# Row gathers queued until their buffer slot is free, and the softmax of a middle super-group spread over the logits of two quads

A Trainium2 kernel in Tile, reviewed for correctness before it was run.

## The reference

~~~python
import numpy as np
import jax
import jax.numpy as jnp
def _softmax(x, axis=-1):
    return jax.nn.softmax(x, axis=axis)
def _gelu(x):
    return jax.nn.gelu(x, approximate=True)
def _silu(x):
    return jax.nn.silu(x)
def _sigmoid(x):
    return jax.nn.sigmoid(x)
def _layernorm(x, axis=-1, eps=1e-05):
    m = jnp.mean(x, axis=axis, keepdims=True)
    v = jnp.var(x, axis=axis, keepdims=True)
    return (x - m) / jnp.sqrt(v + eps)
def _scatter_add(tgt, idx, src, axis=0):
    return tgt.at[idx].add(src)
def _segment_sum(src, seg, n):
    return jax.ops.segment_sum(src, seg, n)
kernel_name = 'mk_gnn_preln_d1_gnn_r8_851e41'
def setup_inputs(seed: int=0):
    np.random.seed(seed)
    _w = jnp.asarray
    def _rec_inputs():
        import jax
        import jax.numpy as jnp
        _gk = jax.random.key(seed)
        x = -0.000202 + 1 * jax.random.normal(jax.random.fold_in(_gk, 1), (12500, 128), jnp.float32)
        src = jax.random.randint(jax.random.fold_in(_gk, 2), (200000,), 0, 12500, jnp.int32)
        dst = jnp.minimum((12500 * jax.random.uniform(jax.random.fold_in(_gk, 3), (200000,)) ** 2.0).astype(jnp.int32), 99999)
        _o = jnp.argsort(dst, stable=True)
        src = src[_o]
        dst = dst[_o]
        edge_attr_64 = 0.000155561 + 1.00019 * jax.random.normal(jax.random.fold_in(_gk, 11), (200000, 64), jnp.float32)
        return (x, src, dst, edge_attr_64)
    x, src, dst, edge_attr_64 = _rec_inputs()
    def _L0_gnn_setup():
        import jax, jax.numpy as jnp
        import numpy as np
        N_NODES, N_EDGES = (6250, 75000)
        NODE_DIM, EDGE_DIM = (128, 64)
        H, HD = (4, 32)
        key = jax.random.key(seed)
        k = jax.random.split(key, 6)
        node_features = jax.random.normal(k[0], (N_NODES, NODE_DIM), jnp.float32)
        edge_indices = jax.random.randint(k[1], (2, N_EDGES), 0, N_NODES, jnp.int32)
        edge_features = jax.random.normal(k[2], (N_EDGES, EDGE_DIM), jnp.float32)
        W_node = jax.random.normal(k[3], (H * HD, NODE_DIM), jnp.float32) / np.sqrt(NODE_DIM).astype(np.float32)
        W_edge = jax.random.normal(k[4], (H * HD, EDGE_DIM), jnp.float32) / np.sqrt(EDGE_DIM).astype(np.float32)
        a = jax.random.normal(k[5], (H, 3 * HD), jnp.float32)
        return {'node_features': node_features, 'edge_indices': edge_indices, 'edge_features': edge_features, 'W_node': W_node, 'W_edge': W_edge, 'a': a}
    _L0_gnn_all = _L0_gnn_setup()
    _L0_gnn_in = {k: v for k, v in _L0_gnn_all.items() if k in ('W_node', 'W_edge', 'a')}
    del _L0_gnn_all
    return {'x': x, 'src': src, 'dst': dst, 'edge_attr_64': edge_attr_64, 'L0_gnn_W_node': _L0_gnn_in['W_node'], 'L0_gnn_W_edge': _L0_gnn_in['W_edge'], 'L0_gnn_a': _L0_gnn_in['a']}
def reference(x, src, dst, edge_attr_64, L0_gnn_W_node, L0_gnn_W_edge, L0_gnn_a):
    import jax
    import jax.numpy as jnp
    def _L0_gnn_ref(node_features, edge_indices, edge_features, W_node, W_edge, a):
        import jax, jax.numpy as jnp
        import numpy as np
        N_NODES, N_EDGES = (6250, 75000)
        NODE_DIM, EDGE_DIM = (128, 64)
        H, HD = (4, 32)
        num_nodes = node_features.shape[0]
        num_edges = edge_indices.shape[1]
        h = (node_features @ W_node.T).reshape(num_nodes, H, HD)
        e = (edge_features @ W_edge.T).reshape(num_edges, H, HD)
        src, tgt = (edge_indices[0], edge_indices[1])
        h_src = h[src]
        h_tgt = h[tgt]
        att_in = jnp.concatenate([h_src, h_tgt, e], axis=-1)
        att = jnp.sum(att_in * a, axis=-1)
        att = jnp.where(att > 0, att, 0.2 * att)
        m = jnp.maximum(jax.ops.segment_max(att, tgt, num_segments=num_nodes), 0.0)
        ex = jnp.exp(att - m[tgt])
        ones = jnp.ones((num_edges,), node_features.dtype)
        deg = jax.ops.segment_sum(ones, tgt, num_segments=num_nodes)
        denom = jax.ops.segment_sum(ex, tgt, num_segments=num_nodes) + (num_edges - deg)[:, None] * jnp.exp(-m)
        w = ex / denom[tgt]
        h_prime = jax.ops.segment_sum(w[:, :, None] * h_src, tgt, num_segments=num_nodes)
        return h_prime.reshape(num_nodes, H * HD)
    edge_index = jnp.stack([src, dst])
    h = jnp.maximum(_layernorm(x, axis=-1), 0.0)
    x = x + _L0_gnn_ref(h, edge_index, edge_attr_64, L0_gnn_W_node, L0_gnn_W_edge, L0_gnn_a)
    return x
_drawn_inputs = setup_inputs
def setup_inputs(seed=0):
    import zlib
    import numpy as np
    out = dict(_drawn_inputs(seed))
    spreads = {}
    factors = {}
    for name, (base, spread) in spreads.items():
        noise = np.random.default_rng([zlib.crc32(name.encode()), seed]).standard_normal(out[name].shape)
        drawn = base * np.exp(spread * noise) if base else spread * noise
        out[name] = jnp.asarray(drawn.astype(out[name].dtype))
    for name, factor in factors.items():
        out[name] = (out[name] * factor).astype(out[name].dtype)
    return out
~~~

## The kernel before

This version passed the check below.

Parts that the change does not touch are left out, as marked.

~~~python
from contextlib import ExitStack
from itertools import chain, islice
import concourse.bass as bass
import concourse.tile as tile
from concourse import mybir
from concourse.masks import make_identity
from concourse._compat import with_exitstack
F32 = mybir.dt.float32
BF16 = mybir.dt.bfloat16
I32 = mybir.dt.int32
U8 = mybir.dt.uint8
AF = mybir.ActivationFunctionType
OP = mybir.AluOpType
AX = mybir.AxisListType
P = 128
H, HD = 4, 32
HW = HD + 1
D = H * HD
EPS = 1e-5
SLOPE = 0.2
LN2 = 0.6931471805599453
R_CNT, R_SRC, ROW = H * HW, H * HW + 1, H * HW + 5
J = 4
GE = J * P
NE = GE - 1
WIDE, NARROW = 112, 80
QG = 4
SBG = 16
PIECES = 3
SIDE = PIECES * H
NODE_T = 9
AT_ONCE = 4
RAW, MORE = 4, 2
QUADS = 8
PLACES_BY = 2
PAIR = 2 * QG
KH = PIECES * H
OFFSETS, OFF_K, FAR = 10, 4, 255.0
CLASSES = (22, 4, NARROW), (36, 4, WIDE), (75, 2, WIDE), (None, 1, NARROW)
FOLDS, PARTS = 1, 3
SQUARE = 32
TWO = 2
HELD = 3
SETS = max(NODE_T, QG * J)
PAD = 1 << 20
# ... lines 46 to 73 left out
):
    nc = tc.nc
    NT = -(-(N + P) // P)
    NP = NT * P
    G = dst_rows.shape[0]
# ... lines 79 to 81 left out
    consts = ctx.enter_context(tc.tile_pool(name="consts", bufs=1))
    dram = ctx.enter_context(tc.tile_pool(name="dram", bufs=1, space=bass.MemoryType.DRAM))
    table = dram.tile([NP, ROW], F32, name="table")
    side = dram.tile([NP, SIDE], BF16, name="side")
    offset = dram.tile([dst.shape[0] // GE, GE], U8, name="offset")
    ident = consts.tile([P, P], F32, name="ident")
    make_identity(nc, ident)
    eps = consts.tile([P, 1], F32, name="eps")
    nc.vector.memset(eps, EPS)
    part = consts.tile([P, 1], F32, name="part")
    nc.gpsimd.iota(part, pattern=[[0, 1]], base=0, channel_multiplier=1,
                   allow_small_or_imprecise_dtypes=True)
    lane = consts.tile([P, WIDE], F32, name="lane")
    nc.gpsimd.iota(lane, pattern=[[1, WIDE]], base=0, channel_multiplier=0,
                   allow_small_or_imprecise_dtypes=True)
    ones = consts.tile([P, P], F32, name="ones")
    nc.vector.memset(ones, 1.0)
    srci = consts.tile([P, G, J], I32, name="srci")
    slot = consts.tile([P, G, J], F32, name="slot")
    all_windows = node_windows(G)
    W = len(all_windows)
# ... lines 103 to 105 left out
    node_at = consts.tile([P, W], F32, name="node_at")
    is_last = consts.tile([P, G, J], BF16, name="is_last")
    base_row = consts.tile([1, W], I32, name="base_row")
    base_side = consts.tile([1, W], I32, name="base_side")
    thru = consts.tile([1, G], F32, name="thru")
    thru_back = consts.tile([1, G], F32, name="thru_back")
    flag = consts.tile([1, 1], I32, name="flag")
# ... lines 113 to 121 left out
    ga_all = consts.tile([P, QUADS, QG, J, ROW], F32, name="ga")
    GA, GATHERED = {}, set()
    arrived = [tc.alloc_semaphore(f"rows{k}") for k in range(QUADS)]
    landings = {}
    def gather(q, rows, width, lo, hi):
        g0, m = quads[q]
        ga = GA[q] = ga_all[:, q % QUADS]
        for i in range(lo, hi):
# ... lines 130 to 132 left out
            for j in range(n):
# ... lines 134 to 136 left out
                if q >= QUADS:
                    came.then_inc(arrived[q % len(arrived)], 16)
                    tc.no_tile_sem_insts.add(came.ins.name)
                    tc.add_to_no_dep_group(f"rows{q}", came.ins)
                    landings[q] = landings.get(q, 0) + 16
    def held_gather(q, i, rows, width):
        nc.vector.memset(ga_all[0:1, q % QUADS, i, 0, 0:1], 0.0)
        gather(q, rows, width, i, i + 1)
    def together(*steps):
        steps = list(steps)
        while steps:
# ... lines 148 to 159 left out
    with tc.manual_schedule():
        nc.sync.dma_start(srci[:, :g_raw], src_by_edge[:, :g_raw])
        of_head = {}
        for m in sorted({m for _, m in supers}):
            for p in range(-(-m // 2)):
                n = min(2, m - 2 * p) * QG
                to = of_head[m, p] = consts.tile([PAIR * KH, H * m * QG], F32, name=f"of_head{m}_{p}")
# ... lines 167 to 171 left out
        amid = consts.tile([P, 3, (QG + 1) * PAIR * KH - KH], BF16, name="pw")
        nc.vector.memset(amid, 0.0)
        by_pair = consts.tile([P, 2 * (PAIR - 1) * KH + KH], F32, name="by_pair")
        mid = (PAIR - 2) * KH
        nc.vector.memset(by_pair, 0.0)
        two = consts.tile([SBG * H, 2 * SQUARE], F32, name="two")
        nc.vector.memset(two, 0.0)
        into = consts.tile([SQUARE, 4 * SQUARE], F32, name="into")
# ... lines 180 to 189 left out
        wcat = consts.tile([P, ROW], F32, name="wcat")
        heads_of = lambda t: t[:, 0:H * HW].rearrange("p (h w) -> p h w", w=HW)
        wblk = consts.tile([P, 2 * H], F32, name="wblk")
        with tc.tile_pool(name="prep", bufs=1) as prep, tc.tile_pool(
            name="prep_ps", bufs=1, space=bass.MemoryType.PSUM
        ) as prep_ps:
            wn = prep.tile([P, D], F32, name="wn")
            nc.scalar.dma_start(wn, w_node)
            we = prep.tile([P, P], F32, name="we")
            nc.scalar.dma_start(we, w_edge2)
            ab = prep.tile([P, 3, H], F32, name="ab")
# ... lines 201 to 204 left out
            ws_ps = prep_ps.tile([P, 2, H], F32, name="ws_ps")
            nc.tensor.matmul(ws_ps, wn, ab[:, 0:2, :], start=True, stop=True)
            we_ps = prep_ps.tile([P, H], F32, name="we_ps")
# ... lines 208 to 214 left out
        def statistics(pool, rows, T):
            assert nc.vector.BN_STATS_DIM == 6
            stats = pool.tile([P, SETS, 6], F32, name="stats")
# ... lines 218 to 222 left out
            both = pool.tile([P, SETS, 2], F32, name="both")
            nc.vector.tensor_tensor(both[:, :T, :], two[:, :, 0, 1:3], two[:, :, 1, 1:3], op=OP.add)
            apart = pool.tile([P, SETS], F32, name="apart")
# ... lines 226 to 229 left out
            rstd = pool.tile([P, SETS], F32, name="rstd")
            nc.scalar.activation(rstd[:, :T], apart[:, :T], AF.Sqrt, bias=eps, scale=1 / D)
            nc.vector.reciprocal(rstd[:, :T], rstd[:, :T])
            shift = pool.tile([P, SETS], F32, name="shift")
# ... lines 234 to 242 left out
        RAWS = {}
# ... lines 244 to 257 left out
        def converted(q, psum, turn_pool, copy):
# ... lines 259 to 261 left out
            def turned_over(i):
                hT_ps = psum.tile([P, 512], F32, name="acc")
# ... lines 264 to 266 left out
                hT = turn_pool.tile([P, J, P], F32, name="hT_e", bufs=2)
# ... lines 268 to 270 left out
            for i in range(m):
# ... lines 272 to 274 left out
                for k in range(J // 2):
                    row_ps = psum.tile([P, 512], F32, name="acc")
# ... lines 277 to 287 left out
        stay = ctx.enter_context(tc.tile_pool(name="stay", bufs=1))
        raw_pool = ctx.enter_context(tc.tile_pool(name="raw", bufs=2))
        load = ctx.enter_context(tc.tile_pool(name="load", bufs=3))
        EA, DB, PW = {}, {}, {}
        db_all = stay.tile([P, 2, QG, GE], I32, name="db")
        cont = stay.tile([1, G + 1], F32, name="cont")
        def fetch_features(q):
            g0, m = quads[q]
            ea = EA[q] = load.tile([P, QG // 2, GE], F32, name="ea")
# ... lines 297 to 308 left out
        with tc.tile_pool(name="node", bufs=2) as node, tc.tile_pool(
            name="node_ps", bufs=2, space=bass.MemoryType.PSUM
        ) as node_ps, tc.tile_pool(name="index", bufs=1) as index, tc.tile_pool(
            name="index_ps", bufs=1, space=bass.MemoryType.PSUM
        ) as index_ps:
            di = index.tile([P, G, J], I32, name="di")
            ends_i = index.tile([1, 4 * G + 2 * W], I32, name="ends_i")
            first = index.tile([1, W], F32, name="first")
# ... lines 317 to 319 left out
            def indexed():
                own, end = ends_i[:, 0:G], ends_i[:, G:2 * G]
                of_window = index.tile([1, 2, G], F32, name="of_window")
# ... lines 323 to 341 left out
                for k, of in enumerate((of_window[:, 0], of_window[:, 1], first)):
                    w = index_ps.tile([P, 512], F32, name=f"wide{k}")[:, 0:of.shape[1]]
# ... lines 344 to 359 left out
            XT, HN, MV = {}, {}, {}
            tgt = node.tile([P, NT, H], F32, name="tgt", bufs=1)
            def load_nodes(b):
                if b < len(sets):
                    t0, T = sets[b]
                    XT[b] = node.tile([P, NODE_T, D], F32, name="xt", bufs=5)
# ... lines 366 to 369 left out
            def node_scaled(b):
                if b < len(sets):
                    HN[b] = node.tile([P, NODE_T, D], F32, name="hn", bufs=2)
                    yield from scaled(HN[b], XT.pop(b), sets[b][1], *MV.pop(b))
            waiting = []
            def turn_nodes(b, t1, m, row):
                hT_ps = node_ps.tile([P, 512], F32, name="hT_ps")
# ... lines 377 to 379 left out
                hT = node.tile([P, 3, P], F32, name="hT")
                nc.vector.tensor_copy(hT[:, :m, :], hT_ps[:, :m, :])
                waiting.append((b, t1, m, hT, row))
            def node_values():
                b, t1, m, hT, row = waiting.pop(0)
                row_ps = node_ps.tile([P, 512], F32, name="row_ps")
                row_ps = row_ps[:, 0:3 * 160].rearrange("p (t r) -> p t r", r=160)
# ... lines 387 to 395 left out
                nc.vector.memset(row[:, :T, R_CNT:R_CNT + 1], 1.0)
                nc.sync.dma_start(by_tile(table, t0, T), row[:, :T, :])
            def pieces():
                tp = node.tile([P, NT, PIECES, H], BF16, name="tp", bufs=1)
# ... lines 400 to 405 left out
            for b in range(4):
                load_nodes(b)
            together(node_statistics(0))
            together(node_statistics(1), node_scaled(0))
            index_steps = indexed()
            norm_raw = several(1, raw_statistics(raw_pool, 0), raw_scaled(0))
            step, steps = 0, sum(-(-T // 3) for T in sizes) - 9
            for b, (t0, T) in enumerate(sets):
                load_nodes(b + 4)
                if b >= len(sets) - 3 and b - len(sets) + 3 < min(2, nq):
                    for piece in (fetch_features(b - len(sets) + 3)
                                  + fetch_targets(b - len(sets) + 3)):
                        nc.sync.dma_start(*piece)
                row = node.tile([P, NODE_T, ROW], F32, name="row")
                later = node_statistics(b + 2)
                soon = node_scaled(b + 1)
                for t1, m in blocks(T, 3):
                    turn_nodes(b, t1, m, row)
                    if len(waiting) > 1:
                        node_values()
                    next(later, None)
                    next(soon, None)
                    while n_early - len(early) < min(step * n_early // steps + 1, n_early):
                        gather_early()
                    step += 1
                    if 4 <= b < 8:
                        next(index_steps, None)
                    if b >= len(sets) - 5:
                        next(norm_raw, None)
                together(later, soon)
            assert not early
            node_values()
            pieces()
            together(index_steps)
            together(norm_raw)
    with tc.tile_pool(name="work", bufs=2) as work, \
            tc.tile_pool(name="turned", bufs=1) as turned, \
            tc.tile_pool(name="ps", bufs=1, space=bass.MemoryType.PSUM) as ps:
        XW, LG, TG, TP, AT, U, DR = {}, {}, {}, {}, {}, {}, {}
# ... lines 445 to 448 left out
        const_ps = ps.tile([P, 512], F32, name="const_ps")
# ... lines 450 to 456 left out
        tops = consts.tile([1, H, len(supers) + 1], F32, name="tops")
        nc.vector.memset(tops, 0.0)
        stack = turned.tile([P, GE], F32, name="stack", bufs=1)
        nc.vector.memset(stack, 0.0)
        def groups(s):
            q0, m = supers[s]
            g0 = quads[q0][0]
            return g0, quads[q0 + m - 1][0] + quads[q0 + m - 1][1] - g0
        def windows(of, size, w, n):
            return nc.values_load_multi_w_load_instructions(
                of[0:1, w:w + n], engines=[mybir.EngineType.SP], min_val=0, max_val=(N - 1) * size,
                skip_runtime_bounds_check_because="a node's row")[1]
# ... lines 469 to 472 left out
        def issue(*kinds, all_of=False):
            for kind in kinds:
                for _ in range(len(due[kind]) if all_of else min(1, len(due[kind]))):
                    nc.sync.dma_start(*due[kind].pop(0))
        def fetch_windows(q):
            w, n = windows_in[q]
            span = class_of(q)[1]
            pw = PW[q] = amid[:, q % 3]
# ... lines 481 to 483 left out
        ROWS = {}
        inputs = work.tile([P, 4, QG, D], F32, name="inputs", bufs=1)
# ... lines 486 to 488 left out
        def fetch_inputs(q):
            w, n = windows_in[q]
            span = class_of(q)[1]
            xw = XW[q] = inputs[:, q % 4]
            if q >= first_fold:
                at = ROWS[q] = windows(base_row, 4 * D, w, 1)
                due["inputs"].append((as_bytes(xw[1:1 + WIDE, 0:PARTS, :]), nodes_at(x, at[0])))
                return
            at = ROWS[q] = windows(base_row, 4 * D, w, n)
            due["inputs"] += [(as_bytes(xw[1:1 + span, i, :]), rows_at(x, at[i], 4 * D, span))
                              for i in range(n)]
        def fetch(q):
            if q not in EA:
                due["features"] += fetch_features(q)
            fetch_windows(q)
            if q not in GATHERED:
                GATHERED.add(q)
                gather(q, table, ROW, raws(q), quads[q][1])
        def fetch_rows(s):
            g0, m = groups(s)
            dr = DR[s] = turned.tile([SBG * H, NE + 2], I32, name="dr", bufs=2)
            nc.sync.dma_start(dr[0:H * m, :],
                              dst_rows[g0:g0 + m, :].unsqueeze(0).to_broadcast([H, m, NE + 2]))
        def open_logits(q):
            if q == supers[of_quad[q]][0]:
                fetch_rows(of_quad[q])
            if q + 2 < nq:
                fetch(q + 2)
            AT[q] = work.tile([P, QG, GE], BF16, name="at")
        def targets(q, i):
# ... lines 519 to 525 left out
            if q >= OFFSETS:
                return
            at = windows_in[q][0] + i // k
            if i < quads[q][1]:
                place = node_ps[:, at:at + 1]
# ... lines 531 to 533 left out
        def place_of(q):
            q0, m = supers[of_quad[q]]
            pair, half = divmod(q - q0, 2)
            return pair, half, half == 1 or q == q0 + m - 1, min(2, m - 2 * pair) * QG * KH
        def logits(q, i):
            if i >= quads[q][1]:
                return
            ea, at = EA[q], AT[q]
            pair, half, full, n = place_of(q)
# ... lines 543 to 553 left out
        def keep_logits(q):
            pair, half, full, n = place_of(q)
            if full and q in LG:
                tg = turned.tile([PAIR * KH, GE], F32, name="tg")
                TG[of_quad[q]] = tg, n, pair
                nc.scalar.copy(tg[:n], LG.pop(q)[:n])
        def select(s):
            if s not in TG:
                return
            tg, n, p = TG.pop(s)
            if not p:
                TP[s] = ps.tile([P, GE], F32, name="t_ps")
            nc.tensor.matmul(TP[s][:groups(s)[1] * H], of_head[supers[s][1], p][:n], tg[:n],
                             start=p == 0, stop=False, skip_group_check=True)
        def add_sources(q):
# ... lines 569 to 572 left out
            if s not in U:
                U[s] = turned.tile([P, J, SBG * H], F32, name="U", bufs=2)
            u = U[s][:, :, 0:sm * H].rearrange("p j (h g) -> p g j h", h=H)[:, g0 - s0:g0 - s0 + m]
            if q >= QUADS:
                nc.scalar.wait_ge(arrived[q % len(arrived)],
                                  sum(landings[a] for a in range(QUADS, q + 1)
                                      if a % len(arrived) == q % len(arrived)))
            taken = nc.scalar.copy(u, GA[q][:, :m, :, R_SRC:R_SRC + H])
            if q >= QUADS:
                tc.declare_no_dep(taken.ins, group=f"rows{q}",
                                  reason="a semaphore counts the gathers of this quad")
# ... lines 584 to 586 left out
        class acc_pool:
            @staticmethod
            def tile(shape, dtype, name):
                return ps.tile(shape, dtype, name=name, bufs=3)
        XS, XE = {}, {}
        KP = {}
        def keeps(s):
            R = groups(s)[1] * H
            dr = DR.pop(s)
            earlier = dr[:R, 0:NE + 1]
            if 0 < s < len(supers) - 1:
                before_ps = acc_pool.tile([P, GE], F32, name="acc")
                nc.scalar.copy(before_ps[:R], earlier)
                earlier = before_ps[:R]
            kp = KP[s] = turned.tile([SBG * H, GE + 1], F32, name="kp")
            nc.vector.tensor_tensor(kp[:R, 1:GE + 1], dr[:R, 1:NE + 2], earlier,
                                    op=OP.is_equal)
        def softmax(s):
            g0, m = groups(s)
            R = m * H
            kp = KP.pop(s)
            same, same_next = kp[:R, 1:GE], kp[:R, 2:GE + 1]
            if s == len(supers) - 1:
                yield
            flush()
            u = U.pop(s)
            select(s)
            t_ps = TP.pop(s)
            for j in range(J):
                nc.tensor.matmul(t_ps[:R, j * P:(j + 1) * P], u[:, j, :R], ident,
                                 start=False, stop=j == J - 1, skip_group_check=True)
            low = turned.tile([P, NE], F32, name="low")
            nc.scalar.mul(low[:R], t_ps[:R, 1:GE], SLOPE)
            yield
            att = t_ps[:R, 1:GE]
            nc.vector.tensor_tensor(att, att, low[:R], op=OP.max)
            final = s == len(supers) - 1
            if not final:
                nc.scalar.copy(low[:R], att)
# ... lines 626 to 634 left out
            ex_ps = ps.tile([P, J * P], F32, name="ex_ps", bufs=2)
# ... lines 636 to 641 left out
            def place(t, k, h):
                at = k * 2 * SQUARE + h * m if cut else (
                    h * m // SQUARE * 2 * SQUARE + k * SQUARE + h * m % SQUARE)
                return t[0:1, at:at + m]
            for rows, at_two, at_row in squares:
                nc.vector.transpose(rows_ps[:, at_row], two[rows, at_two])
            yield
            ends = turned.tile([1, 2, H, SBG + 1], F32, name="ends")
# ... lines 650 to 659 left out
            for k in range(2):
                if m * H <= SQUARE or cut:
                    at = k * 2 * SQUARE if cut else k * SQUARE
                    nc.vector.tensor_copy(into[0:1, at:at + R].rearrange("o (h g) -> o h g", h=H),
# ... lines 664 to 668 left out
            col = turned.tile([SBG * H, 2 * SQUARE], F32, name="col")
# ... lines 670 to 672 left out
            fac = turned.tile([1, H], F32, name="fac", bufs=2)
# ... lines 674 to 693 left out
            if s >= len(supers) - 2:
                XE[s] = turned.tile([P, J, SBG * H], F32, name="xe", bufs=2)
                nc.scalar.copy(XE[s][:, :, 0:R], ex_t)
            xs = turned.tile([P, J, SBG * (H + 1)], F32, name="xs", bufs=2)
# ... lines 698 to 703 left out
        def complete(window=True, all_due=False):
            state["step"] += 1
            division = None
            if divisions and "hold" not in state and (
                    all_due or divisions[0][-1] is None or divisions[0][-1] + 2 <= state["step"]):
                division = divisions.pop(0)
            if begun and window:
                complete_window(*begun.pop())
            if division:
                divide(*division)
        def carry(q, i, ga, hot, acc, fc, stop):
            if not quads[q][0] + i:
                return
            if class_of(q)[0] == 1:
                carried_in(q, i, ga, fc)
            nc.tensor.matmul(acc, hot[:, i, 0, 0:acc.shape[0]], ga[:, i, 0, :], start=False,
                             stop=stop, skip_group_check=class_of(q)[0] == 2)
        def carried_in(q, i, ga, fc):
            if not quads[q][0] + i:
                return
            before = state["before"]
            into = ga[0:1, i, 0, 0:R_CNT + 1]
# ... lines 726 to 736 left out
        def summed(q, i, pt, acc, bank):
            k, span = class_of(q)
            state["before"] = acc
            if k > 1:
                n = QG // k
                if i < QG - 1:
                    return
                den = work.tile([P, 2, H], F32, name="den_of")
                both = bank[:1 + span, 0:n * ROW].rearrange("p (n r) -> p n r", r=ROW)
                nc.scalar.activation(den[:1 + span, 0:n], both[:, :, R_SRC:R_SRC + H], AF.Exp,
                                     scale=-1.0)
                divisions.append((q, None, den[:1 + span, 0:n], n, bank[:1 + span], state["step"]))
                return
            nc.scalar.copy(pt[:1 + span, i, :], acc)
            parts = (2,) if first_fold - 2 <= q < first_fold else ()
            if i + 1 in parts or i == windows_in[q][1] - 1:
                lo = max([at for at in parts if at <= i], default=0)
                den = work.tile([P, QG, H], F32, name="den", bufs=4)
                nc.scalar.activation(den[:1 + span, lo:i + 1, :],
                                     pt[:1 + span, lo:i + 1, R_SRC:R_SRC + H], AF.Exp, scale=-1.0)
                divisions.append((q, pt, den, lo, i + 1, None))
        HOT, RES = {}, {}
        hot_all = work.tile([P, 3, QG, J, 1 + WIDE], F32, name="hot", bufs=1)
        def marks(q):
            g0, m = quads[q]
            hot = hot_all[:, q % 3]
            nc.scalar.copy(hot[:, :m, :, 0], is_last[:, g0:g0 + m, :])
            return hot
        def mark(q, i, hot):
            span = class_of(q)[1]
# ... lines 767 to 781 left out
        READY, RESTED, AHEAD = {}, set(), set()
        def beside_rows(q):
            g0, m = quads[q]
            s = of_quad[q]
            s0, sm = groups(s)
            beside = XS[s][1][:, :, 0:sm * (H + 1)].rearrange("p j (h g) -> p g j h", g=sm)
            nc.scalar.copy(GA[q][:, :m, :, R_CNT:R_SRC + H], beside[:, g0 - s0:g0 - s0 + m])
        def sums(q):
            for a in range(q + 1 if q else 0, min(q + 2, first_fold)):
# ... lines 791 to 801 left out
            pt = work.tile([P, QG, ROW], F32, name="pt", bufs=3) if k == 1 else None
            early = q in HOT
            hot = READY.pop(q) if q in READY else HOT.pop(q) if early else marks(q)
            if q not in RESTED:
                beside_rows(q)
            ga = GA.pop(q)
            def ready(q, i, ga, hot):
                at, span = quads[q][0] + i, class_of(q)[1]
# ... lines 810 to 820 left out
            for i in range(m):
# ... lines 822 to 831 left out
                if new:
                    second = k == 2 and i > 0
                    if not second:
                        bank = ps.tile([P, 512], F32, name="acc", bufs=3)
                    acc = bank[0:1 + span, ROW:2 * ROW] if second else bank[0:1 + span, 0:ROW]
                    fc = fac if g == s0 else None
                carried = new and g > 0
# ... lines 839 to 847 left out
                if k == 1:
                    begun.append((q, i, ga, hot, pt, acc, fc))
                if i % k == 1:
                    carry(q, i - 1, ga, hot, acc, fc, k == 2)
                if i == 2 and QUADS <= q < first_fold - 5 and of_quad[q + 1] == s:
                    READY[q + 1] = marks(q + 1)
                    beside_rows(q + 1)
                    RESTED.add(q + 1)
                if k > 1 and i % k == k - 1:
                    summed(q, i, pt, acc, bank)
                if QUADS <= q < first_fold - 5:
                    if i % TWO == 0 and (q, i + 1) not in AHEAD and i + 1 < m:
                        weighed(nc.vector, ga, i + 1, heads(ex)[:, :, :, g + 1 - s0])
# ... lines 861 to 868 left out
        SHIFT = {}
# ... lines 870 to 872 left out
        rel = consts.tile([P, FOLDS, QG, PARTS], F32, name="rel")
        least = consts.tile([P, 1], F32, name="least")
# ... lines 875 to 886 left out
        def shifts(q, i):
            to = SHIFT[q][:1 + NARROW, i]
            R = 1 + NARROW
# ... lines 890 to 902 left out
        def folded():
# ... lines 904 to 918 left out
            def chunks(q, i):
                bank = ps.tile([P, 512], F32, name="acc", bufs=3)
# ... lines 921 to 924 left out
            def copied(q, i):
                if q not in pts:
                    pts[q] = work.tile([P, QG, ROW], F32, name="pt", bufs=3)
                nc.scalar.copy(pts[q][:1 + NARROW, i], accs.pop((q, i)))
            def fold(q, i, last):
                new = q not in banks
                if new:
                    banks[q] = (ps.tile([P, 512], F32, name="t_ps") if q == nq - 1 else
                                ps.tile([P, 512], F32, name="ex_ps", bufs=2))
# ... lines 934 to 937 left out
            def shares(q):
                acc = banks[q][0:1 + WIDE, 0:PARTS * ROW].rearrange("p (b r) -> p b r", r=ROW)
                state["before"] = banks[q]
                den = work.tile([P, QG, H], F32, name="den", bufs=4)[:1 + WIDE, 0:PARTS]
                nc.scalar.activation(den, acc[:, :, R_SRC:R_SRC + H], AF.Exp, scale=-1.0)
                return q, acc, den
            def finish(q, acc, den):
                R = 1 + WIDE
# ... lines 946 to 952 left out
                res = work.tile([P, QG, D], F32, name="res")[:R, 0:PARTS]
# ... lines 954 to 982 left out
        def divide_ranges(q, den, n, acc):
            issue("results", all_of=True)
            span = class_of(q)[1]
            R = 1 + span
# ... lines 987 to 998 left out
            res = work.tile([P, QG, D], F32, name="res")[:R, 0:n]
# ... lines 1000 to 1003 left out
        def divide(q, pt, den, lo, hi, since):
# ... lines 1005 to 1019 left out
            if not lo:
                RES[q] = work.tile([P, QG, D], F32, name="res")
# ... lines 1022 to 1030 left out
        def all_logits(q):
# ... lines 1032 to 1036 left out
            LG[q] = LG.pop(q - 1) if place_of(q)[1] else ps.tile([P, GE], F32, name="lg")
# ... lines 1038 to 1064 left out
        def continued():
            carried = turned.tile([P, GE], I32, name="rows")[0:1, 0:G].bitcast(F32)
# ... lines 1067 to 1082 left out
        def offsets():
            R = dst.shape[0] // GE // OFF_K
            begins = turned.tile([R, OFF_K], I32, name="off_at")
            nc.sync.dma_start(begins, group_first.rearrange("(p k) -> p k", k=OFF_K))
            yield
            at = turned.tile([R, OFF_K], F32, name="off_f")
# ... lines 1089 to 1091 left out
            to = turned.tile([R, OFF_K, GE], U8, name="off_b")
            for k in range(OFF_K):
                rows = turned.tile([P, GE], I32, name="rows")[:R]
# ... lines 1095 to 1102 left out
        def checked():
            yield from relative()
            assert 2 * W <= GE
            rows = turned.tile([P, GE], I32, name="rows")
# ... lines 1107 to 1110 left out
            bad = turned.tile([1, 2, W], F32, name="bad")
# ... lines 1112 to 1126 left out
            fell = turned.tile([P, -(-G // P)], F32, name="fell")
            nc.vector.memset(fell, 0.0)
            for k, (g0, n) in enumerate(blocks(G, P)):
                rows = turned.tile([P, GE], I32, name="rows")
                nc.scalar.dma_start(rows[:n], dst_rows[g0:g0 + n, 0:NE + 1])
                yield
                falls = turned.tile([P, NE], F32, name="low")
                rows_ps = acc_pool.tile([P, 512], F32, name="acc")[:n, 0:NE]
# ... lines 1135 to 1138 left out
            fell_ps = acc_pool.tile([P, 512], F32, name="acc")[0:1, 0:fell.shape[1]]
            nc.tensor.matmul(fell_ps, ones[:, 0:1], fell, start=True, stop=True)
            worst = turned.tile([1, 3], F32, name="worst")
# ... lines 1142 to 1144 left out
            yield
            nc.vector.tensor_tensor(worst[:, 2:3], worst[:, 0:1], worst[:, 1:2], op=OP.add)
            nc.vector.tensor_scalar(worst[:, 2:3], worst[:, 2:3], 0.5, None, op0=OP.is_gt)
            nc.vector.tensor_copy(flag, worst[:, 2:3])
            yield
        def last_logits(q):
# ... lines 1151 to 1154 left out
            LG[q] = ps.tile([P, GE], F32, name="lg")
# ... lines 1156 to 1163 left out
        def finale(s, held_sums):
# ... lines 1165 to 1167 left out
            state["hold"] = True
            turned_stage, last = softmax(s), nq - 1
            last_hot, last_lg = marked(last), last_logits(last)
            older = chain(sums(last - 2), sums(last - 1))
            step(turned_stage, last_lg, last_lg, turned_stage)
            together(held_sums)
            step(last_lg, last_lg, turned_stage, last_hot)
            complete()
            step(turned_stage, last_hot, turned_stage, turned_stage)
            together(turned_stage)
            together(check_steps)
            select(s + 1)
            step(older, older)
            divide(*divisions.pop(0))
            keeps(s + 1)
            turned_last = softmax(s + 1)
# ... lines 1184 to 1186 left out
            step(turned_last)
            divide(*divisions.pop(0))
            redo = nc.values_load(flag[0:1, 0:1], min_val=0, max_val=1)
            together(turned_last)
            topped()
            together(older)
            return redo
        with tc.manual_schedule():
            for q in range(min(2, nq)):
                fetch(q)
                issue("weights", all_of=True)
            on_vector = nc.vector.tensor_copy
            assert supers[0] == (0, 2) and supers[1] == (2, 2)
            held = [(q, i) for q in range(raw, min(QUADS, nq)) for i in range(raws(q), quads[q][1])]
            GATHERED.update(range(raw, QUADS))
            def some(*numbers):
                for n in numbers:
                    for _ in range(min(n, len(held))):
                        held_gather(*held.pop(0), table, ROW)
                    yield
            together(some(2, 0, 1, 0, 1), *late(0, on_vector), normed(1),
                     continued())
            together(some(1, 0, 1, 0, 1), *late(1, on_vector), all_logits(0), normed(2))
            together(some(0, 0, 1), all_logits(1), raw_statistics(raw_pool, 3))
            check_steps = checked()
            for s, (q0, m) in enumerate(supers):
                ahead = list(range(q0 + m, sum(supers[s + 1]))) if s + 1 < len(supers) else []
                now, ahead = ahead[:1], ahead[1:]
                beside = [sums(q0 - 1)] if s not in (0, 2) else [] if s else late(2) + [raw_scaled(3)]
                beside += late(raw) if s == 1 else [offsets()] if s == 2 else []
                if s == len(supers) - 2:
                    redo = finale(s, held_sums)
                    break
                turned_stage = softmax(s)
                if not s:
                    beside.insert(0, some(1, 1, 1, 1, 1, len(held)))
                together(*beside, *map(all_logits, now), turned_stage)
                assert not held
                for k in range(m if s == 1 else m - 1):
                    now, ahead = ahead[:1], ahead[1:]
                    several_sums = [sums(q0 + k)]
                    if s == len(supers) - 3:
                        held_sums = sums(q0 + k + 1)
                        several_sums.append(islice(held_sums, HELD))
                    early_marks = (marked(first_fold - 2, first_fold - 1)
                                   if s == len(supers) - 3 else iter(()))
                    together(early_marks, chain(*several_sums), *map(all_logits, now), *([] if s else [normed(raw)]))
                    if s > 4:
                        next(check_steps, None)
                if s < 2:
                    complete(all_due=True)
                for a in ahead:
                    together(all_logits(a))
                if not s:
                    together(*late(3))
            folded()
    with tc.If(redo > 0):
        tile_any_order(tc, x[0:NP], src, dst_in_turn, edge_t, table, side, wblk, ident, part, out[0:NP], by_tile,
                       E)
@with_exitstack
def tile_any_order(ctx, tc, x, src, dst, edge_t, table, side, wblk, ident, part, out, by_tile, E):
    nc = tc.nc
    NP, EP = x.shape[0], src.shape[0]
    NT = NP // P
    pool = ctx.enter_context(tc.tile_pool(name="any", bufs=1))
    psum = ctx.enter_context(tc.tile_pool(name="any_ps", bufs=1, space=bass.MemoryType.PSUM))
    dram = ctx.enter_context(tc.tile_pool(name="any_dram", bufs=1, space=bass.MemoryType.DRAM))
    states = dram.tile([NP + P, ROW], F32, name="states")
    zero = pool.tile([P, 9, ROW], F32, name="zero")
# ... lines 1256 to 1259 left out
    trash = pool.tile([P, 1], F32, name="trash")
    nc.vector.tensor_scalar(trash, part, float(NP), None, op0=OP.add)
    mid = pool.tile([P, 1], F32, name="mid")
    nc.vector.memset(mid, 63.0 * LN2)
    power = pool.tile([P, 1], F32, name="power")
    nc.scalar.activation(power, part, AF.Exp, bias=mid, scale=-LN2)
    bound = pool.tile([P, 1], F32, name="bound")
# ... lines 1267 to 1270 left out
    with tc.For_i(0, EP // (2 * P), 1) as pair:
        eT = pool.tile([P, 1, P], F32, name="any_eT")
        nc.sync.dma_start(eT, pairs[:, bass.ds(pair, 1), :])
        lg = psum.tile([P, 2, H], F32, name="any_lg")
        nc.tensor.matmul(lg, eT[:, 0, :], wblk, start=True, stop=True)
        for c in range(2):
            si = pool.tile([P, 1], I32, name="any_si")
            di = pool.tile([P, 1], I32, name="any_di")
            nc.sync.dma_start(si, src_c[bass.ds(pair * 2 + c, 1)].rearrange("c p o -> (c p) o"))
            nc.sync.dma_start(di, dst_c[bass.ds(pair * 2 + c, 1)].rearrange("c p o -> (c p) o"))
            dfl = pool.tile([P, 1], F32, name="any_df")
            nc.vector.tensor_scalar(dfl, di, float(NP - 1), None, op0=OP.min)
            nc.vector.tensor_copy(di, dfl)
            ga = pool.tile([P, ROW], F32, name="any_ga")
            tg = pool.tile([P, SIDE], BF16, name="any_tg")
            st = pool.tile([P, ROW], F32, name="any_st")
            for o, i, ix in ((ga, table, si), (tg, side, di),
                             (st, states[0:NP], di)):
                nc.gpsimd.indirect_dma_start(
                    out=o, out_offset=None, in_=i,
                    in_offset=bass.IndirectOffsetOnAxis(ap=ix[:, 0:1], axis=0))
            dT = psum.tile([P, P], F32, name="any_dT")
            nc.tensor.transpose(dT, dfl.to_broadcast([P, P]), ident)
            same = pool.tile([P, P], F32, name="any_same")
            nc.vector.tensor_tensor(same, dT, dfl.to_broadcast([P, P]), op=OP.is_equal)
            att = pool.tile([P, H], F32, name="any_att")
            nc.vector.tensor_tensor(att, lg[:, c, :], ga[:, R_SRC:R_SRC + H], op=OP.add)
            for k in range(PIECES):
                nc.vector.tensor_tensor(att, att, tg[:, k * H:(k + 1) * H],
                                        op=OP.add)
            nc.vector.scalar_tensor_tensor(att, att, SLOPE, att, op0=OP.mult, op1=OP.max)
            aT = psum.tile([P, H, P], F32, name="any_aT")
            for h in range(H):
                nc.tensor.transpose(aT[:, h, :], att[:, h:h + 1].to_broadcast([P, P]), ident)
            masked = pool.tile([P, H, P], F32, name="any_masked")
            nc.vector.tensor_tensor(masked, aT, same.unsqueeze(1).to_broadcast([P, H, P]), op=OP.mult)
            top = pool.tile([P, H], F32, name="any_top")
# ... lines 1308 to 1310 left out
            ex = pool.tile([P, 2, H], F32, name="any_ex")
# ... lines 1312 to 1318 left out
            sums = psum.tile([P, ROW], F32, name="any_sums")
            nc.tensor.matmul(sums[:, 0:R_SRC + 1], same, ga[:, 0:R_SRC + 1], start=True, stop=True)
            acc = st[:, 0:H * HW].rearrange("p (h w) -> p h w", w=HW)
            nc.vector.tensor_tensor(acc, acc, ex[:, 1, :].unsqueeze(2).to_broadcast([P, H, HW]),
                                    op=OP.mult)
            nc.vector.tensor_tensor(st[:, 0:R_SRC], st[:, 0:R_SRC], sums[:, 0:R_SRC], op=OP.add)
            nc.vector.tensor_copy(old, top)
            late = pool.tile([P, 2], F32, name="any_late")
# ... lines 1327 to 1329 left out
            ati = pool.tile([P, 1], I32, name="any_ati")
# ... lines 1331 to 1334 left out
    for t0, T in blocks(NT, 9):
        tab = pool.tile([P, 9, ROW], F32, name="any_tab")
        nc.sync.dma_start(tab[:, :T, :], by_tile(states[0:NP], t0, T))
        xt = pool.tile([P, 9, D], F32, name="any_xt")
        nc.sync.dma_start(xt[:, :T, :], by_tile(x, t0, T))
        others = pool.tile([P, 9], F32, name="any_others")
        nc.vector.tensor_scalar(others[:, :T], tab[:, :T, R_CNT], -1.0, float(E),
                                op0=OP.mult, op1=OP.add)
        den = pool.tile([P, 9, H], F32, name="any_den")
# ... lines 1344 to 1349 left out
        res = pool.tile([P, 9, D], F32, name="any_res")
# ... lines 1351 to 1355 left out
_INS = ['x', 'src', 'dst', 'edge_attr_64', 'L0_gnn_W_node', 'L0_gnn_W_edge', 'L0_gnn_a']
def laid_out(x, src, dst, edge, w_node, w_edge, a):
    import numpy as np
    N, E = x.shape[0], src.shape[0]
    G = -(-E // NE)
    NP = -(-(N + max(P, PARTS * WIDE)) // P) * P
# ... lines 1362 to 1403 left out
def kernel(**inputs):
# ... lines 1405 to 1411 left out
    for name, v in laid_out(*[_np.asarray(inputs[n]) for n in _INS]).items():
        v = _np.ascontiguousarray(v)
        arrays[f"in_{name}_dram"] = v
        args.append(nc.dram_tensor(f"in_{name}_dram", v.shape, _mybir.dt.from_np(v.dtype), kind="ExternalInput").ap())
    N, E = inputs["x"].shape[0], inputs["src"].shape[0]
    args.append(nc.dram_tensor("out_0_dram", arrays["in_x_dram"].shape, _mybir.dt.float32, kind="ExternalOutput").ap())
# ... lines 1418 to 1422 left out
~~~

## The change

The softmax of a super-group is a long chain of dependent small steps. In the middle of the run it is now stretched over two quads of logits instead of one, so that the engines have other work while the chain waits. This moves logits further ahead of the weighted sums, so a quad's row gather can come due before its slot of the eight-slot `ga_all` has been consumed. Such gathers wait in the list `LATER` and are issued in order once quad `q - QUADS` is recorded in `SUMMED`. The first super-groups and the last four keep their old order.

~~~diff
--- before.py
+++ after.py
@@ -496,15 +496,21 @@
                 return
             at = ROWS[q] = windows(base_row, 4 * D, w, n)
             due["inputs"] += [(as_bytes(xw[1:1 + span, i, :]), rows_at(x, at[i], 4 * D, span))
                               for i in range(n)]
+        LATER, SUMMED = [], set()
+        def gather_next():
+            while LATER and (LATER[0] < QUADS or LATER[0] - QUADS in SUMMED):
+                q = LATER.pop(0)
+                gather(q, table, ROW, raws(q), quads[q][1])
         def fetch(q):
             if q not in EA:
                 due["features"] += fetch_features(q)
             fetch_windows(q)
             if q not in GATHERED:
                 GATHERED.add(q)
-                gather(q, table, ROW, raws(q), quads[q][1])
+                LATER.append(q)
+            gather_next()
         def fetch_rows(s):
             g0, m = groups(s)
             dr = DR[s] = turned.tile([SBG * H, NE + 2], I32, name="dr", bufs=2)
             nc.sync.dma_start(dr[0:H * m, :],
@@ -600,22 +606,29 @@
                 earlier = before_ps[:R]
             kp = KP[s] = turned.tile([SBG * H, GE + 1], F32, name="kp")
             nc.vector.tensor_tensor(kp[:R, 1:GE + 1], dr[:R, 1:NE + 2], earlier,
                                     op=OP.is_equal)
+        def spread(s):
+            return 3 <= s < len(supers) - 4
         def softmax(s):
             g0, m = groups(s)
             R = m * H
             kp = KP.pop(s)
             same, same_next = kp[:R, 1:GE], kp[:R, 2:GE + 1]
             if s == len(supers) - 1:
+                yield
+            if spread(s):
+                yield
                 yield
             flush()
             u = U.pop(s)
             select(s)
             t_ps = TP.pop(s)
             for j in range(J):
                 nc.tensor.matmul(t_ps[:R, j * P:(j + 1) * P], u[:, j, :R], ident,
                                  start=False, stop=j == J - 1, skip_group_check=True)
+            if spread(s):
+                yield
             low = turned.tile([P, NE], F32, name="low")
             nc.scalar.mul(low[:R], t_ps[:R, 1:GE], SLOPE)
             yield
             att = t_ps[:R, 1:GE]
@@ -745,11 +758,16 @@
                 both = bank[:1 + span, 0:n * ROW].rearrange("p (n r) -> p n r", r=ROW)
                 nc.scalar.activation(den[:1 + span, 0:n], both[:, :, R_SRC:R_SRC + H], AF.Exp,
                                      scale=-1.0)
                 divisions.append((q, None, den[:1 + span, 0:n], n, bank[:1 + span], state["step"]))
+                SUMMED.add(q)
+                gather_next()
                 return
             nc.scalar.copy(pt[:1 + span, i, :], acc)
             parts = (2,) if first_fold - 2 <= q < first_fold else ()
+            if i == windows_in[q][1] - 1:
+                SUMMED.add(q)
+                gather_next()
             if i + 1 in parts or i == windows_in[q][1] - 1:
                 lo = max([at for at in parts if at <= i], default=0)
                 den = work.tile([P, QG, H], F32, name="den", bufs=4)
                 nc.scalar.activation(den[:1 + span, lo:i + 1, :],
@@ -1219,9 +1237,14 @@
                     break
                 turned_stage = softmax(s)
                 if not s:
                     beside.insert(0, some(1, 1, 1, 1, 1, len(held)))
-                together(*beside, *map(all_logits, now), turned_stage)
+                if spread(s):
+                    together(*beside, *map(all_logits, now), islice(turned_stage, 3))
+                    now, ahead = ahead[:1], ahead[1:]
+                    together(*map(all_logits, now), turned_stage)
+                else:
+                    together(*beside, *map(all_logits, now), turned_stage)
                 assert not held
                 for k in range(m if s == 1 else m - 1):
                     now, ahead = ahead[:1], ahead[1:]
                     several_sums = [sums(q0 + k)]
~~~

## The check

The check is the build for the chip, then a run in the instruction-level simulator with its race detector on. The run must end, and the outputs must be finite and agree with the reference within bounds. The ways it can end:

A. it passes
B. a data race: two accesses to the same memory (SBUF, PSUM or DRAM) that nothing orders, a PSUM bank conflict among them
C. a semaphore race: a wait that different increments can meet, or an increment or clear that is not ordered with a wait and can change what the wait sees
D. deadlock or hang: instructions wait on each other for ever, whether the build finds the cycle, the simulator stops, or the run times out
E. NaN or inf turns up in an output or on the way
F. wrong values: finite, but they differ from the reference by more than the check allows
G. a read of memory that was never written or still holds another tile's data, or an access out of bounds
H. the build refuses the kernel: no space, an operand or instruction that the hardware rules do not allow, or a check of the builder such as low-precision accumulation
I. the chip stops the program with an error

## The review, before the run

**Slots of `ga_all` (highest stake).** `gather(q)` overwrites `ga_all[:, q % QUADS]`, last read by `sums(q - 8)`. Tile orders accesses as the program emits them, so an early gather would silently replace rows still needed.

In a spread super-group starting at q0 with four quads, the new order has five stages:
- `sums(q0-1)` with logits q0+4;
- logits q0+5 with the rest of softmax;
- `sums(q0)` with logits q0+6;
- `sums(q0+1)` with logits q0+7;
- `sums(q0+2)` alone.

`open_logits(q)` fetches q+2. Logits q0+4 asks for q0+6, which needs q0-2: done, or completed by the gate. Logits q0+5 asks for q0+7, which needs q0-1, summed in the first stage. Logits q0+6 asks for q0+8, which needs q0, still running. The old unconditional gather would have been wrong here; the gate holds it until `SUMMED.add(q)`.

**Is `SUMMED` set late enough, and always?** For k=4 and k=2 it is set at i=3, after `if i < QG - 1: return`. The shown carry runs earlier, at `i % k == 1`. The shown `weighed(..., i + 1, ...)` needs an even i, so it does not follow i=3. For k=1 it is set at the last window, after `carry` and the copy to `pt`. That window may sit in `begun` until the next `complete()`, which delays the gather into the next quad's sums and no further.

**Is every gather emitted before its consumer?** `add_sources(q)` needs `GA[q]` and `landings[q]`. `gather(q0+8)` is emitted by the start of `sums(q0+1)`, and its logits start in the next super-group. `gather(q0+7)` is emitted by the start of `sums(q0)`, two stages before its logits finish. At the start, quads 8 and 9 need 0 and 1, already summed. `LATER` is FIFO with increasing q, and q below 8 passes at once.

**Semaphores.** The wait sums `landings[a]` over equal residues up to q. Every term exists by then and counts 16 per DMA. Increments for q+8 follow `sums(q)`, which follows softmax, which follows the scalar wait for q, so no wait can be met by the next round. Pool waits only for earlier-emitted work, so no cycle appears there.

**Generators.** `islice(turned_stage, 3)` consumes the two leading yields and the new one after the source matmuls. The second `together` resumes at `low = ...`. `KP.pop(s)` still runs at the first step. `ahead` slices are safe when empty. `finale` uses super-groups outside `spread`, so its counted steps do not shift.

**PSUM.** `const_ps` 1, `t_ps` 1, `ex_ps` 2, `acc` 3 and `lg` 1 make eight banks, unchanged. `lg` already passed from pair to pair inside a super-group without a softmax `flush()`, so the delayed `flush()` should not strand it. `t_ps` of s is read at least until `nc.scalar.copy(low[:R], att)`, in the second round of the second `together`. The next super-group's first pair is complete only when logits q0+5 end. Where k is 4 or 2, an undivided sums bank can stay live across the logits-only stage, leaving two `acc` slots.

**Two-slot tiles.** `U`, `dr`, `xs` and `fac` advance at most one super-group ahead.

**Least trusted place.** `kp` has one slot. If `keeps(s+1)` were emitted inside the second quad's `all_logits`, it would now come before softmax(s) last reads `kp`, and the build would report a slot deadlock. The call is in omitted lines. `finale` calls `keeps(s + 1)` only after `together(turned_stage)`, and `spread` stops before `len(supers) - 4`. Both fit a call at a super-group's last quad, with the two-quad super-groups excluded. A two-quad super-group at index `len(supers) - 4` would break this.

**DMA issue lists.** Logits without sums, and probably sums without logits, already occurred before, so each side appears to issue its own `due` entries.

**Numerics.** No arithmetic changes.

Chances: A 0.66, B 0.04, C 0.03, D 0.10, E 0.01, F 0.07, G 0.04, H 0.04, I 0.01.
Forecast: A.

## The result

The version passed the check. It also gave the right result on a Trainium2 chip.

## An earlier try

An earlier version of this change deadlocked:

~~~text
DeadlockException: Deadlock detected!
Tile kp_13969 (needed by I-13970, InstTensorTensor from kernel.py::602) is waiting for a slot of tag 'kp' (without tag= or offset=, a tile's tag is its name) of pool 'turned' (bufs=1); all of that tag's slots are held by kp_13644.
If the tiles on a line above must be live at the same time, raise bufs= for their tag or give some of them another tag.
  line 1430, in kernel: with _tile.TileContext(nc) as tc:
~~~

From that version to this one:

~~~diff
--- before.py
+++ after.py
@@ -491,25 +491,31 @@
             span = class_of(q)[1]
             xw = XW[q] = inputs[:, q % 4]
             if q >= first_fold:
                 at = ROWS[q] = windows(base_row, 4 * D, w, 1)
                 due["inputs"].append((as_bytes(xw[1:1 + WIDE, 0:PARTS, :]), nodes_at(x, at[0])))
                 return
             at = ROWS[q] = windows(base_row, 4 * D, w, n)
             due["inputs"] += [(as_bytes(xw[1:1 + span, i, :]), rows_at(x, at[i], 4 * D, span))
                               for i in range(n)]
+        LATER, SUMMED = [], set()
+        def gather_next():
+            while LATER and (LATER[0] < QUADS or LATER[0] - QUADS in SUMMED):
+                q = LATER.pop(0)
+                gather(q, table, ROW, raws(q), quads[q][1])
         def fetch(q):
             if q not in EA:
                 due["features"] += fetch_features(q)
             fetch_windows(q)
             if q not in GATHERED:
                 GATHERED.add(q)
-                gather(q, table, ROW, raws(q), quads[q][1])
+                LATER.append(q)
+            gather_next()
         def fetch_rows(s):
             g0, m = groups(s)
             dr = DR[s] = turned.tile([SBG * H, NE + 2], I32, name="dr", bufs=2)
             nc.sync.dma_start(dr[0:H * m, :],
                               dst_rows[g0:g0 + m, :].unsqueeze(0).to_broadcast([H, m, NE + 2]))
         def open_logits(q):
             if q == supers[of_quad[q]][0]:
                 fetch_rows(of_quad[q])
             if q + 2 < nq:
@@ -596,19 +602,19 @@
             earlier = dr[:R, 0:NE + 1]
             if 0 < s < len(supers) - 1:
                 before_ps = acc_pool.tile([P, GE], F32, name="acc")
                 nc.scalar.copy(before_ps[:R], earlier)
                 earlier = before_ps[:R]
             kp = KP[s] = turned.tile([SBG * H, GE + 1], F32, name="kp")
             nc.vector.tensor_tensor(kp[:R, 1:GE + 1], dr[:R, 1:NE + 2], earlier,
                                     op=OP.is_equal)
         def spread(s):
-            return 3 <= s < len(supers) - 3
+            return 3 <= s < len(supers) - 4
         def softmax(s):
             g0, m = groups(s)
             R = m * H
             kp = KP.pop(s)
             same, same_next = kp[:R, 1:GE], kp[:R, 2:GE + 1]
             if s == len(supers) - 1:
                 yield
             if spread(s):
                 yield
@@ -747,21 +753,26 @@
             if k > 1:
                 n = QG // k
                 if i < QG - 1:
                     return
                 den = work.tile([P, 2, H], F32, name="den_of")
                 both = bank[:1 + span, 0:n * ROW].rearrange("p (n r) -> p n r", r=ROW)
                 nc.scalar.activation(den[:1 + span, 0:n], both[:, :, R_SRC:R_SRC + H], AF.Exp,
                                      scale=-1.0)
                 divisions.append((q, None, den[:1 + span, 0:n], n, bank[:1 + span], state["step"]))
+                SUMMED.add(q)
+                gather_next()
                 return
             nc.scalar.copy(pt[:1 + span, i, :], acc)
             parts = (2,) if first_fold - 2 <= q < first_fold else ()
+            if i == windows_in[q][1] - 1:
+                SUMMED.add(q)
+                gather_next()
             if i + 1 in parts or i == windows_in[q][1] - 1:
                 lo = max([at for at in parts if at <= i], default=0)
                 den = work.tile([P, QG, H], F32, name="den", bufs=4)
                 nc.scalar.activation(den[:1 + span, lo:i + 1, :],
                                      pt[:1 + span, lo:i + 1, R_SRC:R_SRC + H], AF.Exp, scale=-1.0)
                 divisions.append((q, pt, den, lo, i + 1, None))
         HOT, RES = {}, {}
         hot_all = work.tile([P, 3, QG, J, 1 + WIDE], F32, name="hot", bufs=1)
         def marks(q):
~~~

## Which parts matter

Each of these was run through the same check:

- the change without its part at lines 506 to 506 (from `gather(q, table, ROW, raws(q), quads[q][1])`) of the kernel before: was refused by the build ("AssertionError: I-3198: dep I-3171 has no proc /   line 1440, in kernel: with _tile.TileContext(nc) as tc:")

## Why

The version passed the check and was right on a Trainium2 chip. Two parts of the change carry it, and the failed builds separate them.

**The gather gate.** `gather(q)` writes `ga_all[:, q % QUADS]`, which `sums(q - 8)` reads and rewrites. In a spread super-group of four quads that starts at quad q0, logits q0+6 ask for q0+8 while `sums(q0)` is being emitted. The line `LATER[0] - QUADS in SUMMED` holds that gather back. `SUMMED.add(q)` stands at the end of a quad's sums: past `if i < QG - 1: return` where k is 4 or 2, and at the last window where k is 1.

The run with the old `gather(q, table, ROW, raws(q), quads[q][1])` left in `fetch` decides this. In it `LATER` is never filled, so each gather goes out as soon as `fetch` reaches it, whether or not its slot is free. The build refused it with "AssertionError: I-3198: dep I-3171 has no proc".

A likely reading is this. Gathers with `q >= QUADS` are taken out of the automatic semaphores by `tc.no_tile_sem_insts.add(came.ins.name)`. Those of quad q share the group `rows{q}`, and the copy in `add_sources` is, in the lines shown, exempted from that group alone. If gather q+8 is emitted before `sums(q)` is done, accesses of `sums(q)` meet a writer of group `rows{q+8}`. They then need an order from an instruction that has no automatic semaphore. The message does not say which instructions the two numbers are.

**The single `kp` slot.** In the earlier try the holder, kp_13644, comes first in code order. The waiter, kp_13969, comes later; its first write is I-13970, the `tensor_tensor` in `keeps`. With `bufs=1`, the later `keeps` waits for the slot until the last reads of the holder are done. The reads shown are `same` and `same_next` in `softmax`. The deadlock fits reads that stand after I-13970 in code order: `keeps` of the next super-group emitted inside the second `together`, beside the rest of `turned_stage`.

That would happen if the next super-group had only two quads, so that its logits ended there. The earlier bound `len(supers) - 3` spread one more super-group. The bound `len(supers) - 4` leaves it in the old order.

The run with the old gather line emits what the earlier try emitted, apart from this bound, and it reports no slot deadlock. The earlier try had ungated gathers too, yet reported the deadlock. So the tighter bound alone removed the deadlock. The gate with the looser bound was not run.

**Semaphore counts.** The wait in `add_sources` adds `landings[a]` over equal residues up to q, which needs `gather(q)` to be emitted before it. The list is first in, first out, with q rising, and `gather_next()` is called from both `fetch` and `summed`. Quad q+8 reuses the semaphore of q, but its gather is emitted after `SUMMED.add(q)`, and so after the wait for q. An early entry into `SUMMED` would bring back the ungated order for that quad (not run).

**Generator steps.** `islice(turned_stage, 3)` takes the two leading yields and the one after the source matmuls, so the second `together` resumes at `low = ...`. `finale` counts its own steps by hand. Its super-groups lie outside `spread`, so those counts do not move.

**PSUM and two-slot tiles.** The shown tiles still fill eight banks. The build found no slot deadlock and the race detector reported nothing, which closes these places for this schedule.

The evidence does not settle the sizes of the tail super-groups or the line that calls `keeps`; both are omitted.

## On a chip

A run on a Trainium2 chip gave the right result, which covers one set of timings. The Trainium skill, page "DMA: Bandwidth & Descriptors", states that DMAs are not ordered by queue and that only the full semaphore count means that the data has landed; the code waits for the full total of `landings` per residue before the next gather on that semaphore is emitted, so no particular risk is shown to be left.

## The review in hindsight

The forecast was right, and the deciding steps were the quad-by-quad trace of slots and the look at `kp`. The trace found that logits q0+6 ask for q0+8 while q0 is still being summed, and concluded that "The old unconditional gather would have been wrong here". The run with that line left in was refused.

The review named the single `kp` slot as the least trusted place, and said that a second-quad `keeps(s+1)` would show as a slot deadlock in the build. The earlier try deadlocked on exactly that tag. The review inferred from `finale` and the bound that two-quad super-groups are excluded, and the tighter bound agrees with this.

One statement went too far: "an early gather would silently replace rows still needed". The run was not silent; the build stopped it with an assertion. The code hinted at trouble with dependencies: the gathers are listed in `tc.no_tile_sem_insts`, and only the copy in `add_sources` is shown to be exempt from `rows{q}`. No such exemption is shown for an access that meets the gather of another quad. The effect of the missing gate was therefore named wrongly, though the need for it was not.

## What to carry to other kernels

When one stage is stretched so that another runs further ahead, check every ring and every one-slot tile again for the new distance, and also at the short groups at the ends: here an eight-slot ring needed a gate, and a one-slot tile needed a tighter bound. Where transfers are taken out of automatic ordering and exempted one group at a time, make sure that no access can meet the transfer of another round. When a build reports one fault, look for a second behind it: the earlier try also lacked the gate, and a run with only its bound tightened failed differently.
